# A change to a kernel

A Trainium2 kernel in raw Bass. Each change is traced through the code before it is run; then its result is given, and at the end why.

## The inputs

From the reference program:

~~~python
kernel_name = 'mk_adj_resnorm_d2_adj_r2_380c8d'
~~~

The reference program's inputs, by name, type and shape:

~~~text
x: float32 [2048, 512]
adj: float32 [2048, 2048]
L0_gnn_rel_pair_index: int32 [10000, 2]
L0_gnn_Wq: float32 [512, 512]
L0_gnn_bq: float32 [512]
L0_gnn_Wk: float32 [512, 512]
L0_gnn_bk: float32 [512]
L1_gnn_W_seq: float32 [512, 512]
L1_gnn_a1: float32 [32]
L1_gnn_a2: float32 [32]
L1_gnn_W_out: float32 [512, 512]
L1_gnn_b_out: float32 [512]
~~~

## The kernel

This version passes the check below. Parts that the changes do not touch are left out, as marked.

~~~python
from contextlib import ExitStack
import numpy as np
import concourse.bass as bass
from concourse import mybir
ALU = mybir.AluOpType
ACT = mybir.ActivationFunctionType
X = mybir.AxisListType.X
F32 = mybir.dt.float32
F16 = mybir.dt.float16
BF16 = mybir.dt.bfloat16
I32 = mybir.dt.int32
P = 128
class Stage:
    def __init__(self, sem, steps):
        self.sem, self.n, self.at = sem, len(steps), {s: i for i, s in enumerate(steps)}
    def after(self, turn, step):
        return turn * self.n + (self.at[step] + 1)
def two_layer_graph_attention(nc, x, adj, pairs, Wq, bq, Wk, bk, W_seq, a1, a2, W_out, b_out, out):
    N, D = x.shape
    E = pairs.shape[0]
    NB = N // P
    KT = D // P
# ... lines 23 to 36 left out
    SENT = 11
    AGAIN = ((0, 4), (4, 6), (6, 10), (10, 16))
    assert N * N < FAR < 2 ** 23
    with ExitStack() as ctx:
        def sb(name, shape, dt=F32):
            return ctx.enter_context(nc.sbuf_tensor(name, shape, dt))
        def sem(name):
            return ctx.enter_context(nc.semaphore(name))
# ... lines 45 to 56 left out
        arenaA = sb("arenaA", [P, NB * D])
# ... lines 58 to 63 left out
        ones = sb("ones", [P, P])
        before = sb("before", [P, P])
# ... lines 66 to 75 left out
        gid = sb("gid", [P, 1])
        nval = sb("nval", [P, 4])
        nvali = sb("nvali", [P, 1], I32)
        c8 = sb("c8", [P, 2, 8])
        c8i = sb("c8i", [P, 2, 8], I32)
        rhs8 = sb("rhs8", [P, 8, 2], F16)
        cur = sb("cur", [P, 13])
        attv = sb("attv", [P, 3, H0])
        tmp = sb("tmp", [P, 16])
        gate = sb("gate", [P, 6])
# ... lines 86 to 92 stand in the diff
        selfw = sb("selfw", [P, 2, NB])
        nbw = sb("nbw", [P, NB])
        lone = sb("lone", [P, 2, NB])
        mg = sb("mg", [P, H0])
        tg = sb("tg", [P, 9])
        wv = sb("wv", [P, 4])
        bias = sb("bias", [P, 2])
        stats = sb("stats", [P, NB, 6])
        mv = sb("mv", [P, NB, 2])
        rstd = sb("rstd", [P, 2, NB])
# ... lines 103 to 110 left out
        Wa = sb("Wa", [P, KT, 2, H1])
# ... lines 112 to 117 left out
        WT = part(arenaA, 0, [2, KT, D])
        xso = part(arenaA, 4096, [2, D])
        xsoT = part(arenaA, 5120, [2, KT, P])
# ... lines 121 to 130 left out
        ksb = part(arenaA, 5120, [D])
        prod = part(arenaA, 5632, [D])
# ... lines 133 to 142 left out
        Wraw = part(arenaC, 4096, [2, KT, D])
        ax = part(arenaC, 0, [NB, D])
        Wse = part(adjbuf, 14 * 1024, [KT, D])
        wtmp = part(adjbuf, 12 * 1024, [KT, H1, D1])
# ... lines 147 to 165 left out
        c_pr, c_w, c_b = sem("c_pr"), sem("c_w"), sem("c_b")
        c_x = [sem(f"c_x{q}") for q in range(4)]
        c_row = [sem("c_row0"), sem("c_row1")]
        c_av, c_we, c_a12 = sem("c_av"), sem("c_we"), sem("c_a12")
        masks, cleared, idx_made = sem("masks"), sem("cleared"), sem("idx_made")
        high_done, low_done = sem("high_done"), sem("low_done")
        w_turned, w_evac_a = sem("w_turned"), sem("w_evac_a")
        row_cast, row_turned, row_evac, row_listed = (sem(n) for n in ("row_cast", "row_turned", "row_evac", "row_listed"))
        row_sent = [sem("row_sent0"), sem("row_sent1")]
        ax_made, ax_saved = sem("ax_made"), sem("ax_saved")
        link_d = sem("link_d")
        off_made, nv_made = sem("off_made"), sem("nv_made")
        listed8, c_so = sem("listed8"), sem("c_so")
        so_turned, so_evac, qk_made, k_saved = sem("so_turned"), sem("so_evac"), sem("qk_made"), sem("k_saved")
        rows_made, ue_made, u_saved = sem("rows_made"), sem("ue_made"), sem("u_saved")
        ex8_made, sums_made = sem("ex8_made"), sem("sums_made")
        scat_made, fast_done, pairs_ready = sem("scat_made"), sem("fast_done"), sem("pairs_ready")
        slow_link, slow_done, slow_wload = sem("slow_link"), sem("slow_done"), sem("slow_wload")
        a_gather, a_scatter = sem("a_gather"), sem("a_scatter")
        m_made, m_store, b_own, b_m = sem("m_made"), sem("m_store"), sem("b_own"), sem("b_m")
        w_made, w_store, c_gather = sem("w_made"), sem("w_store"), sem("c_gather")
        mx_made, e_made = sem("mx_made"), sem("e_made")
        again = [sem(f"again{q}") for q in range(4)]
        scaled, corr_made, summed = sem("scaled"), sem("corr_made"), sem("summed")
        var_made, root_made, x1_made = sem("var_made"), sem("root_made"), sem("x1_made")
        l1_load, wa_made = sem("l1_load"), sem("wa_made")
        x_turned, x_evac, seq_made, seq_saved, s12_saved = (
# ... lines 193 to 203 left out
        A_dve = Stage(sem("A_dve"), [f"hot{c}" for c in range(NCH)] + ["shift", "so", "idx", "prod", "red", "att",
# ... lines 205 to 227 left out
        cnt_made, cnt_summed, bad_made, bad_summed, flag_made = (
            sem(n) for n in ("cnt_made", "cnt_summed", "bad_made", "bad_summed", "flag_made"))
# ... lines 230 to 255 left out
        def bank(n, width=512):
            return ps[:, n, 0:width]
        RB = ps[:, 5:8, :].rearrange("p a b -> p (a b)")[:, 0:10 * P].rearrange("p (r e) -> p r e", r=10)
        R0 = ps[:, 6:8, :].rearrange("p a (r e) -> p (a r) e", e=P)
        NW = 2 * KT
# ... lines 261 to 267 left out
        def sent(b):
            return 16 * ((b - SENT) // 2 + 1)
# ... lines 270 to 273 left out
        Wx = part(stage, 0, [KT, 2, HC])
        xT = part(stage, 2304, [2, KT, P])
# ... lines 276 to 309 left out
        Wo = part(spare, 0, [KT, D])
        hT = part(spare, 2048, [2, KT, P])
# ... lines 312 to 320 left out
        def _(sp):
# ... lines 322 to 329 left out
            sp.dma_start(pr[:, 0:TC, :], pairs[0:TC * P, :].rearrange("(p t) c -> p t c", p=P)).then_inc(c_pr, 16)
            sp.dma_start(pr[0:TAIL, TC, :], pairs[TC * P:E, :]).then_inc(c_pr, 16)
            load_row(0)
            load_x(0)
            load_row(1)
            load_x(1)
            load_x(2)
            load_x(3)
            load_row(2)
            load_row(3)
# ... lines 340 to 347 stand in the diff
            def send_row(b):
                sp.wait_ge(row_cast, b + 1)
                if b == 12:
                    sp.wait_ge(wa_made, 2)
                sp.dma_start_transpose(adjT[:, b], arowh[:, b % 2, :]).then_inc(row_sent[b % 2], 16)
            for b in range(5, NB):
                load_row(b)
                if b - 2 >= SENT:
                    send_row(b - 2)
            send_row(NB - 2)
# ... lines 358 to 360 left out
            for k in range(KT - 1):
                load_wx(k, l1_load)
            send_row(NB - 1)
            load_wx(KT - 1, l1_load)
            sp.wait_ge(row_turned, 2 * SENT)
            for k in range(2):
                sp.wait_ge(row_sent[k], 16 * len(range(SENT + (k + SENT) % 2, NB, 2)))
# ... lines 368 to 374 left out
            with sp.If(P < count):
# ... lines 376 to 383 left out
                for k in range(KT):
# ... lines 385 to 387 left out
            with sp.If(misfit < 1):
                sp.dma_start(Wo, W_out.rearrange("(b p) d -> p b d", p=P)).then_inc(o_load, 16)
                sp.dma_start(bo, b_out.rearrange("(o d) -> o d", o=1).to_broadcast([P, D])).then_inc(o_load, 16)
# ... lines 391 to 395 left out
            with sp.If(0 < misfit):
# ... lines 397 to 402 left out
                sp.dma_start(eB[:, 0, :], etab[0, 0:1, :].to_broadcast([P, N])).then_inc(c_eb, 16)
                sp.dma_start(eB[:, 1, :], etab[1, 0:1, :].to_broadcast([P, N])).then_inc(c_eb, 16)
                with sp.Fori(1, H1) as h:
                    sp.wait_ge(L_dve.sem, L_dve.after(h - 1, f"t2_{NB - 1}"))
                    sp.dma_start(eB[:, 0, :], etab[0, bass.ds(h, 1), :].to_broadcast([P, N])).then_inc(c_eb, 16)
                    sp.dma_start(eB[:, 1, :], etab[1, bass.ds(h, 1), :].to_broadcast([P, N])).then_inc(c_eb, 16)
                sp.wait_ge(L_dve.sem, L_dve.n * H1)
                sp.dma_start(Wo, W_out.rearrange("(b p) d -> p b d", p=P)).then_inc(o_load, 16)
                sp.dma_start(bo, b_out.rearrange("(o d) -> o d", o=1).to_broadcast([P, D])).then_inc(o_load, 16)
# ... lines 412 to 417 left out
        def _(pool):
            g = nc.gpsimd
            g.memset(ident[:], 0.0).then_inc(masks, 1)
            g.memset(ones[:], 1.0).then_inc(masks, 1)
# ... lines 422 to 432 left out
            g.affine_select(out=before[:], in_=ones[:], compare_op=ALU.is_gt, fill=0.0, base=0,
                            pattern=[[-1, P]], channel_multiplier=1).then_inc(masks, 1)
            g.affine_select(out=below[:], in_=ones[:], compare_op=ALU.is_gt, fill=0.0, base=0,
# ... lines 436 to 448 left out
            def pass_gate(k, stage, step):
                g.tensor_tensor(gate[:, k:k + 1], ones[:, 0:1], ones[:, 1:2], ALU.mult).then_inc(stage.sem, 1)
# ... lines 451 to 522 left out
        def _(pe):
            t = nc.tensor
            pe.wait_ge(masks, 11)
            def turn_rows(b):
                pe.wait_ge(row_cast, b + 1)
                if b >= 2:
                    pe.wait_ge(row_evac, 2 * (b - 1))
                for j in range(NB):
                    ins = t.transpose(turn_banks(b)[:, j, :], arowh[:, b % 2, j * P:(j + 1) * P], identh[:])
                    if j % 8 == 7:
                        ins.then_inc(row_turned, 1)
            def multiply(b, lo, hi):
                if lo == 0 and b < SENT:
                    pe.wait_ge(row_evac, 2 * (b + 1))
                if lo == 0 and b >= SENT:
                    pe.wait_ge(row_sent[b % 2], sent(b))
                if lo == 0:
                    if b >= 2:
                        pe.wait_ge(ax_saved, b - 1)
                for j in range(lo, hi):
                    if b == 0:
                        pe.wait_ge(low_done, j + 1)
                    for w in range(2):
                        ins = t.matmul(bank(4 + b % 2), adjT[:, b, j, :], xsplit[:, w, j, :],
                                       start=(j == 0 and w == 0), stop=(j == NB - 1 and w == 1))
                if hi == NB:
                    ins.then_inc(ax_made, 1)
            def turn_weights():
                pe.wait_ge(c_w, 32)
                for g in range(NW):
                    if g >= 2:
                        pe.wait_ge(w_evac_a, g - 1)
                    for n in range(4):
                        ins = t.transpose(bank(6 + g % 2)[:, n * P:(n + 1) * P],
                                          Wraw[:, g // KT, n, (g % KT) * P:(g % KT + 1) * P], ident[:])
                    ins.then_inc(w_turned, 1)
            def pair_offsets():
# ... lines 560 to 562 left out
                t.matmul(ps[:, 6, 1:2], ones[:], nval[:, 1:2], start=True, stop=True).then_inc(off_made, 1)
            def pair_list():
                pe.wait_ge(pair_step.sem, pair_step.after(0, "hot8"))
                for k in range(8):
                    ins = t.matmul(ps[:, 7, 0:2], ohot8[:, k, :], rhs8[:, k, :], start=(k == 0), stop=(k == 7))
                ins.then_inc(listed8, 1)
            def pair_turn():
                pe.wait_ge(c_so, 32)
                for w in range(2):
                    for k in range(KT):
# ... lines 573 to 585 stand in the diff
                flat = diag.rearrange("p r e -> p (r e)")
                for to, k in ((6, 0), (7, 512), (0, 1024)):
                    n = min(512, 10 * P - k)
                    t.matmul(ps[:, to, 0:n], ones[:], flat[:, k:k + n], start=True, stop=True)
                pe.wait_ge(ue_made, 1)
                t.transpose(ps[:, 1, 0:P], Ue[:], ident[:]).then_inc(rows_made, 1)
            def pair_sums():
                pe.wait_ge(cnt_made, 1)
                pe.wait_ge(u_saved, 1)
                t.matmul(ps[:, 1, 144:160], Up[:], deg[:, 2, :], start=True, stop=True)
                pe.wait_ge(pair_step.sem, pair_step.after(0, "akeep"))
                t.matmul(ps[:, 1, 128:137], pmat[:, 0, :], curS[:], start=True, stop=True).then_inc(sums_made, 1)
            def pair_scatter():
                pe.wait_ge(pair_step.sem, pair_step.after(0, "vsel"))
                t.matmul(ps[:, 1, 192:240], Ue[:], vsel[:].rearrange("p c b -> p (c b)"), start=True,
                         stop=True).then_inc(scat_made, 1)
            def count_rows():
# ... lines 603 to 635 stand in the diff
                    pe.wait_ge(D_.sem, D_.after(u, f"hot{c}"))
                    for tt in range(c * CH, min(T, (c + 1) * CH)):
                        ins = t.matmul(ps[:, 0, 0:2], ohot[:, c % 2, tt - c * CH, :], prh[:, tt, :],
                                       start=(tt == 0), stop=(tt == T - 1))
                    ins.then_inc(M_.sem, 1)
                pe.wait_ge(a_gather, 32 * (u + 1))
                for w in range(2):
                    for k in range(KT):
                        ins = t.transpose(ps[:, 1 + w, k * P:(k + 1) * P], xso[:, w, k * P:(k + 1) * P], ident[:])
                ins.then_inc(M_.sem, 1)
                pe.wait_ge(S_.sem, S_.after(u, "xT1"))
                for w in range(2):
                    for k in range(KT):
                        t.matmul(bank(3 + w), xsoT[:, w, k, :], WT[:, w, k, :], start=(k == 0), stop=False)
                    ins = t.matmul(bank(3 + w), ones[0:1, :], bqk[0:1, w, :], start=False, stop=True)
# ... lines 651 to 653 left out
                for k in range(0, 10 * P, 512):
                    n = min(512, 10 * P - k)
                    ins = t.matmul(ps[:, 5 + k // 512, 0:n], ones[:], flat[:, k:k + n], start=True, stop=True)
# ... lines 657 to 668 left out
            def loop_c(u):
                pe.wait_ge(C_dve.sem, C_dve.after(u, "wx"))
                for b in range(NB):
                    if b >= 8:
                        pe.wait_ge(C_dve.sem, C_dve.after(u, f"add{b - 8}"))
                    t.matmul(bank(b % 8), wide[:, b * P:(b + 1) * P], xso[:, 0, :],
                             start=True, stop=True).then_inc(C_pe.sem, 1)
            def pe_many_pairs(count):
                pe.wait_ge(fast_done, 1)
                pe.wait_ge(ax_saved, NB)
                every_tile(pe, loop_a, count)
                every_tile(pe, loop_b, count)
# ... lines 681 to 686 stand in the diff
                                   start=False, stop=(w == 1), skip_group_check=True)
                ins.then_inc(corr_made, 1)
            def turn_x1(b):
                pe.wait_ge(x1_made, b + 1)
                if b >= 2:
                    pe.wait_ge(x_evac, b - 1)
                for k in range(KT):
                    ins = t.transpose(bank(b % 2)[:, k * P:(k + 1) * P], x1[:, b, k * P:(k + 1) * P], ident[:])
                ins.then_inc(x_turned, 1)
            def make_seq(b):
                pe.wait_ge(x_evac, b + 1)
                for s in range(2):
# ... lines 699 to 701 left out
                    for k in range(KT):
                        ins = t.matmul(half_bank(n), xT[:, b % 2, k, :], Wx[:, k, s, :], start=(k == 0),
                                       stop=(k == KT - 1))
# ... lines 705 to 719 left out
            def turn_hidden(b):
                if b >= 2:
                    pe.wait_ge(h_evac, b - 1)
                for k in range(KT):
                    ins = t.transpose(bank(4 + b % 2)[:, k * P:(k + 1) * P], hid[:, b, k * P:(k + 1) * P], ident[:])
                ins.then_inc(h_turned, 1)
            def project(b):
# ... lines 727 to 730 left out
                for k in range(KT):
                    ins = t.matmul(bank(6 + b % 2), hT[:, b % 2, k, :], Wo[:, k, :], start=False, stop=(k == KT - 1),
# ... lines 733 to 744 left out
                    for j in range(NB):
                        pe.wait_ge(L_dve.sem, L_dve.after(h, f"p_{j}"))
                        for b in range(NB):
                            ins = t.matmul(ps[:, b // 8, (b % 8) * (D1 + 1):(b % 8 + 1) * (D1 + 1)],
                                           p_buf[:, j % 2, b * P:(b + 1) * P], seqh[:, j, :],
                                           start=(j == 0 and b % 8 == 0), stop=(j == NB - 1), skip_group_check=True)
                        ins.then_inc(L_pe.sem, 1)
            def pe_sum_flags():
                pe.wait_ge(bad_made, 1)
                t.matmul(ps[:, 3, 64:65], ones[:], bad[:, 3:4], start=True, stop=True).then_inc(bad_summed, 1)
# ... lines 755 to 766 stand in the diff
                make_seq(0)
                turn_x1(1)
                for b in range(1, NB):
                    if b + 2 < NB:
                        correct(b + 2)
                    if b + 1 < NB:
                        turn_x1(b + 1)
                    make_seq(b)
                    spread_keys(b - 1)
                spread_keys(NB - 1)
# ... lines 777 to 780 left out
                t.matmul(ps[:, 7, 0:H1], ones[0:H1, :], gm[0:H1, 1, :], start=True, stop=True).then_inc(g_all, 1)
# ... lines 782 to 784 left out
            def pe_second_layer():
                misfit = misfits(pe)
                with pe.If(misfit < 1):
                    for b in range(NB):
# ... lines 789 to 798 left out
                        for k in range(KE):
                            pe.wait_ge(e_mul, b * KE + k + 1)
                            t.matmul(bank(2 + b % 2), ehot[:, b % 2, k, :], G[:, b % GR, k, 0:D],
# ... lines 802 to 810 left out
                        turn_hidden(b)
                        project(b)
                with pe.If(0 < misfit):
                    pe_dense()
                    pe.wait_ge(L_dve.sem, L_dve.n * H1)
                    open_bank(6)
                    open_bank(7)
                    for b in range(NB):
                        turn_hidden(b)
                        project(b)
# ... lines 821 to 831 stand in the diff
        def _(act):
            s = nc.scalar
            def cast_row(b):
                act.wait_ge(c_row[b % 2], 16 * (b // 2 + 1))
                if b >= 2:
                    if b - 2 < SENT:
                        act.wait_ge(row_turned, 2 * (b - 1))
                    else:
                        act.wait_ge(row_sent[b % 2], sent(b - 2))
                    act.wait_ge(row_listed, b - 1)
                s.activation(arowh[:, b % 2, :], arow[:, b % 2, :], ACT.Identity,
                             accum_out=deg[:, 0, b:b + 1]).then_inc(row_cast, 1)
            def high(b):
                s.copy(xsplit[:, 0, b, :], x_in[:, b, :]).then_inc(high_done, 1)
            def save_turned(b):
                for k in range(2):
                    act.wait_ge(row_turned, 2 * b + k + 1)
                    s.copy(adjT[:, b, 8 * k:8 * k + 8, :], turn_banks(b)[:, 8 * k:8 * k + 8, :]).then_inc(row_evac, 1)
            def save_ax(b):
                act.wait_ge(ax_made, b + 1)
                s.copy(ax[:, b, :], bank(4 + b % 2)).then_inc(ax_saved, 1)
            cast_row(0)
            for q in range(4):
                act.wait_ge(c_x[q], 16)
                for b in range(4 * q, 4 * q + 4):
                    high(b)
                if q == 0:
                    save_turned(0)
                if q == 1:
                    cast_row(1)
            save_turned(1)
            cast_row(2)
# ... lines 864 to 872 stand in the diff
                if b < SENT:
                    save_turned(b)
                save_ax(b - 2)
                if b == 3:
                    for g in range(NW):
                        act.wait_ge(w_turned, g + 1)
                        s.copy(WT[:, g // KT, g % KT, :], bank(6 + g % 2)).then_inc(w_evac_a, 1)
                if b == 13:
                    act.wait_ge(so_turned, 1)
                    for w in range(2):
                        s.copy(xsoT[:, w].rearrange("p k e -> p (k e)"), bank(6 + w)).then_inc(so_evac, 1)
            def last_rows():
                for b in (NB - 2, NB - 1):
                    block_step(b)
                act.wait_ge(pair_step.sem, pair_step.after(0, "mx8"))
                s.activation(pe8[:, 3, :], pe8[:, 2, :], ACT.Exp).then_inc(ex8_made, 1)
                s.activation(pe8[:, 4, :], pe8[:, 0, :], ACT.Exp, scale=-1.0).then_inc(ex8_made, 1)
# ... lines 890 to 896 stand in the diff
                act.wait_ge(A_pe.sem, A_pe.after(u, "turn"))
                for w in range(2):
                    s.copy(xsoT[:, w].rearrange("p k e -> p (k e)"), bank(1 + w)).then_inc(A_act.sem, 1)
                act.wait_ge(A_pe.sem, A_pe.after(u, "qk"))
                s.copy(ksbm, bank(4)).then_inc(A_act.sem, 1)
            def loop_b(u):
# ... lines 903 to 908 stand in the diff
                act.wait_ge(mx_made, 1)
                s.activation(rt[:, 1], rt[:, 0], ACT.Exp, scale=-1.0).then_inc(e_made, 1)
                s.activation(rt[:, 2], rt[:, 0], ACT.Exp, scale=-1.0, bias=bias[:, 0:1]).then_inc(e_made, 1)
                act.wait_ge(slow_wload, 16 * (KT + 1))
            def scale_x(b):
                for q, (lo, hi) in enumerate(AGAIN):
                    if b == lo:
                        act.wait_ge(again[q], 16)
                if b >= 2:
                    act.wait_ge(summed, b - 1)
                s.activation(bank(4 + b % 2), x_again(b), ACT.Identity,
                             scale=selfw[:, 1, b:b + 1]).then_inc(scaled, 1)
            def root(b):
                act.wait_ge(var_made, b + 1)
                s.activation(rstd[:, 0, b:b + 1], mv[:, b, 1:2], ACT.Sqrt, bias=bias[:, 1:2]).then_inc(root_made, 1)
            def save_xT(b):
# ... lines 925 to 927 left out
                s.copy(xT[:, b % 2].rearrange("p k e -> p (k e)"), bank(b % 2)).then_inc(x_evac, 1)
            def save_seq(b):
                for k in range(2):
                    n = 2 * b + k
                    act.wait_ge(seq_made, n + 1)
                    s.copy(seq[:, b, k * D // 2:(k + 1) * D // 2], half_bank(n)[:, 0:D // 2]).then_inc(seq_saved, 1)
                    s.copy(s12[:, b, k, :], half_bank(n)[:, D // 2:D // 2 + H1]).then_inc(s12_saved, 1)
            def save_keys(b):
# ... lines 936 to 940 left out
                s.copy(kbuf[:, b % 8].rearrange("p k c -> p (k c)"), ps[:, 7, 0:KE * KW]).then_inc(keys_saved, 1)
            def copy_turned(b):
# ... lines 943 to 945 left out
                s.copy(hT[:, b % 2].rearrange("p k e -> p (k e)"), bank(4 + b % 2)).then_inc(h_evac, 1)
            def lay_bias(b):
# ... lines 948 to 952 left out
                s.copy(bank(6 + b % 2), bo).then_inc(bias_laid, 1)
            def elu_part(b, measured=0):
# ... lines 955 to 959 left out
                s.activation(zt[:, b % 2, :], bank(6 + b % 2), ACT.Relu, scale=-1.0).then_inc(z_neg, 1)
                act.wait_ge(z_neg, b + 1)
                s.activation(ze[:, b % 2, :], zt[:, b % 2, :], ACT.Exp, scale=-1.0).then_inc(z_exp, 1)
            def spread_of(b):
                act.wait_ge(z_used, b + 1)
                s.activation(zt[:, b % 2, :], x1[:, b, :], ACT.Identity, accum_out=stats[:, b, 0:1]).then_inc(stat, 1)
                act.wait_ge(stat, 3 * b + 1)
                s.activation(mv[:, b, 0:1], stats[:, b, 0:1], ACT.Identity, scale=-1.0 / D).then_inc(stat, 1)
                act.wait_ge(stat, 3 * b + 2)
                s.activation(zt[:, b % 2, :], x1[:, b, :], ACT.Square, bias=mv[:, b, 0:1],
                             accum_out=mv[:, b, 1:2]).then_inc(stat, 1)
# ... lines 971 to 982 stand in the diff
                        scale_x(b + 3)
                    if b == 0:
                        save_xT(0)
                    if b + 1 < NB:
                        root(b + 1)
                    if b >= 1:
                        save_xT(b)
                    if b >= 1:
                        save_seq(b - 1)
                    if b >= 2:
                        save_keys(b - 2)
                save_seq(NB - 1)
                save_keys(NB - 2)
                save_keys(NB - 1)
            def act_second_layer():
# ... lines 998 to 1035 left out
                with act.If(0 < misfit):
# ... lines 1037 to 1041 left out
                    s.activation(EF[:, 3], z[:, 0], ACT.Exp, scale=SLOPE).then_inc(exps_made, 1)
                    for k in range(2):
                        act.wait_ge(s1_turned, k + 1)
                        s.copy(eT[0:H1, k, :], ps[0:H1, 0:4, :].rearrange("p a b -> p (a b)")).then_inc(s1_saved, 1)
                    for b in range(NB):
                        lay_bias(b)
                        copy_turned(b)
                        elu_part(b)
                    last_roots(0, NB - 4, 2 * NB - 4)
                    last_roots(NB - 4, NB, 2 * NB)
            count = how_many(act)
# ... lines 1053 to 1063 stand in the diff
            v = nc.vector
            links, sp_args = [0], [0]
            def link(ins):
                links[0] += 1
                ins.then_inc(link_d, 1)
                dve.wait_ge(link_d, links[0])
            v.memset(cur[:], 0.0)
            v.memset(pr[:], 0).then_inc(cleared, 1)
            dve.wait_ge(c_pr, 32)
            link(v.tensor_copy(prf[:], pr[:]))
            v.scalar_tensor_tensor(aidx[:], prf[:, :, 0], float(N), prf[:, :, 1], ALU.mult, ALU.add).then_inc(idx_made, 1)
# ... lines 1075 to 1094 left out
            def score_weights(step):
                k = step // 2
                if step % 2 == 0:
                    link(v.tensor_tensor(wtmp.rearrange("p k h d -> p (k h) d"),
                                         Wse.rearrange("p k (h d) -> p (k h) d", h=H1),
                                         a12[:, k, :].unsqueeze(1).to_broadcast([P, KT * H1, D1]), ALU.mult))
# ... lines 1101 to 1117 left out
            def place_pairs():
# ... lines 1119 to 1122 left out
                v.tensor_tensor(ohot8, c8[:, 0, :].unsqueeze(2).to_broadcast([P, 8, P]),
                                iota[:, 0:P].unsqueeze(1).to_broadcast([P, 8, P]), ALU.is_equal).then_inc(pair_step.sem, 1)
            def fetch_pairs():
                dve.wait_ge(listed8, 1)
                link(v.tensor_scalar_add(cur[:, 0:2], ps[:, 7, 0:2], -1.0))
                v.tensor_scalar_max(curi[:], cur[:, 0:2], 0.0).then_inc(pair_step.sem, 1)
                dve.wait_ge(pair_step.sem, pair_step.after(0, "cur"))
                link(v.tensor_scalar(pint[:, 0:1], curi[:, 0:1], P - 1, None, ALU.bitwise_and))
                link(v.tensor_scalar(pint[:, 1:2], curi[:, 0:1], P.bit_length() - 1, None, ALU.arith_shift_right))
                link(v.tensor_copy(pe1[:, 0:2], pint[:]))
# ... lines 1133 to 1140 stand in the diff
                v.tensor_scalar(tmp[:, 2:3], cur[:, 0:1], 0.0, None, ALU.is_ge)
                v.scalar_tensor_tensor(rowsrc[:, 1:2], cur[:, 0:1], float(N), cur[:, 1:2], ALU.mult, ALU.add)
                link(v.tensor_scalar(rowsrc[:, 2:10], attv[:, 0, :], float(D0) ** -0.5, 0.0, ALU.mult, ALU.max))
                dve.wait_ge(row_cast, NB)
                v.tensor_tensor(diag, ident[:].unsqueeze(1).to_broadcast([P, 10, P]),
                                rowsrc[:].unsqueeze(2).to_broadcast([P, 10, P]), ALU.mult).then_inc(pair_step.sem, 1)
            def weigh_pairs():
                dve.wait_ge(rows_made, 1)
                same, dup, prior = pmat[:, 0, :], pmat[:, 1, :], pmat[:, 2, :]
                v.tensor_scalar(same, R0[:, 0, :], cur[:, 0:1], None, ALU.is_equal)
                link(v.scalar_tensor_tensor(dup, R0[:, 1, :], rowsrc[:, 1:2], before[:], ALU.is_equal, ALU.mult))
                v.tensor_tensor(prod8[:, 0:6], R0[:, 2:8, :], same.unsqueeze(1).to_broadcast([P, 6, P]), ALU.mult)
                link(v.tensor_tensor(prod8[:, 6:8], ps[:, 0, 0:2 * P].rearrange("p (r e) -> p r e", r=2),
                                     same.unsqueeze(1).to_broadcast([P, 2, P]), ALU.mult))
# ... lines 1155 to 1166 left out
            def lone_rows():
                dve.wait_ge(cnt_made, 1)
# ... lines 1169 to 1172 left out
            def share_pairs():
# ... lines 1174 to 1186 left out
                v.tensor_tensor(vsel[:], lead3[:].unsqueeze(2).to_broadcast([P, 3, NB]),
                                bsel[:].unsqueeze(1).to_broadcast([P, 3, NB]), ALU.mult).then_inc(pair_step.sem, 1)
# ... lines 1189 to 1193 left out
            def measure():
                dve.wait_ge(cnt_summed, 1)
                v.tensor_scalar_min(ek[:, :, 16], ps[:, 3, 0:NB], 2048.0)
                v.tensor_scalar_add(eend[:, 0, :], ps[:, 3, 0:NB], 0.5)
                v.tensor_reduce(bad[:, 0:1], over[:], X, ALU.max)
                v.tensor_reduce(bad[:, 1:2], deg[:, 2, :], X, ALU.max)
                link(v.tensor_reduce(bad[:, 2:3], ps[:, 3, NB:2 * NB], X, ALU.max))
                v.tensor_tensor(eend[:, 1, :], eend[:, 0, :], deg[:, 2, :], ALU.add)
                v.tensor_scalar(bad[:, 0:1], bad[:, 0:1], 0.0, None, ALU.is_gt)
                v.tensor_scalar(bad[:, 1:2], bad[:, 1:2], 16.0, None, ALU.is_gt)
                link(v.tensor_scalar(bad[:, 2:3], bad[:, 2:3], float(KE * P), None, ALU.is_gt))
                v.tensor_reduce(bad[:, 3:4], bad[:, 0:3], X, ALU.add).then_inc(bad_made, 1)
            def weigh_rows():
# ... lines 1207 to 1209 left out
                link(v.tensor_tensor(lone[:], lone[:], tmp[:].unsqueeze(1).to_broadcast([P, 2, NB]), ALU.mult))
# ... lines 1211 to 1232 left out
                        dve.wait_ge(c_a12, 32)
                    score_weights(b - 4)
            count_pairs()
            place_pairs()
            fetch_pairs()
            def last_rows():
                listing(NB - 3)
                listing(NB - 2)
                attend()
                listing(NB - 1)
# ... lines 1243 to 1250 stand in the diff
                dve.wait_ge(row_cast, NB)
                dve.wait_ge(row_listed, NB)
                v.tensor_tensor(deg[:, 2, :], deg[:, 0, :], deg[:, 1, :], ALU.subtract)
                v.tensor_tensor(mv[:, :, 0], deg[:, 0, :], deg[:, 1, :], ALU.subtract).then_inc(cnt_made, 1)
                v.tensor_scalar(wide0, iota[:], cur[:, 0:1], 1.0, ALU.subtract, ALU.is_equal)
            def at(rows, u):
                return rows[:, bass.ds(u, 1), :]
            def as_slot(tile):
                return tile[:].unsqueeze(1)
            def loop_a(u):
# ... lines 1261 to 1263 left out
                for c in range(NCH):
# ... lines 1265 to 1267 left out
                    v.tensor_tensor(ohot[:, c % 2, 0:n, :], pos[:, c * CH:c * CH + n].unsqueeze(2).to_broadcast([P, n, P]),
                                    iota[:, 0:P].unsqueeze(1).to_broadcast([P, n, P]), ALU.is_equal).then_inc(S.sem, 1)
# ... lines 1270 to 1276 left out
                v.tensor_tensor(prodm, bank(3), ksbm, ALU.mult).then_inc(S.sem, 1)
                own("prod")
# ... lines 1279 to 1285 left out
                v.tensor_tensor(diagm, ident[:].unsqueeze(1).to_broadcast([P, 10, P]),
                                rowsrc[:].unsqueeze(2).to_broadcast([P, 10, P]), ALU.mult).then_inc(S.sem, 1)
# ... lines 1288 to 1316 left out
                v.tensor_tensor(prod8m, RB[:, 2:10, :], same.unsqueeze(1).to_broadcast([P, H0, P]),
# ... lines 1318 to 1384 left out
            def loop_c(u):
# ... lines 1386 to 1403 left out
                for b in range(NB):
                    dve.wait_ge(C_pe.sem, C_pe.after(u, f"corr{b}"))
                    v.tensor_tensor(ax[:, b, :], ax[:, b, :], bank(b % 8), ALU.add).then_inc(S.sem, 1)
                own(f"add{NB - 1}")
                v.memset(wv[:, 3:4], 0.0).then_inc(S.sem, 1)
            def many_pairs(count):
# ... lines 1410 to 1424 left out
                dve.wait_ge(l1_load, 16 * KT)
                dve.wait_ge(ax_saved, NB)
# ... lines 1427 to 1436 left out
                tie(v.tensor_tensor(rt[:, 3], rt[:, 1], selfw[:, 1, :].unsqueeze(2).to_broadcast([P, NB, H0]), ALU.mult))
# ... lines 1438 to 1454 left out
                v.memset(xwh, 0.0)
                v.memset(wide0, 0.0).then_inc(slow_done, 1)
                dve.wait_ge(slow_done, 1)
            count = how_many(dve)
            both = links[0]
            with dve.If(P < count):
                last_rows()
                many_pairs(count)
            many_end, links[0] = links[0], both
            with dve.If(count < P + 1):
# ... lines 1465 to 1473 stand in the diff
                measure_rows(b)
            def measure_rows(b, link=link):
                link(v.bn_stats(stats[:, b, :], x1[:, b, :]))
                v.bn_aggr(mv[:, b, :], stats[:, b, :]).then_inc(var_made, 1)
            def norm_rows(b):
                dve.wait_ge(root_made, b + 1)
                link(v.reciprocal(rstd[:, 1, b:b + 1], rstd[:, 0, b:b + 1]))
                v.tensor_scalar(x1[:, b, :], x1[:, b, :], mv[:, b, 0:1], rstd[:, 1, b:b + 1], ALU.subtract,
                                ALU.mult).then_inc(x1_made, 1)
            def save_scores(b):
# ... lines 1484 to 1493 left out
            def pick_edges(c, link):
# ... lines 1495 to 1500 left out
                link(v.tensor_tensor(pick[:, 0], kiota.unsqueeze(1).to_broadcast([P, 4 * KE, 16]),
                                     spot[:, 0].unsqueeze(2).to_broadcast([P, 4 * KE, 16]), ALU.is_equal))
# ... lines 1503 to 1522 left out
            def add_elu(b, link=None):
                dve.wait_ge(z_exp, b + 1)
                v.scalar_tensor_tensor(zt2[:, b % 2, :], bank(6 + b % 2), 0.0, ze[:, b % 2, :], ALU.max, ALU.add).then_inc(z_sum, 1)
# ... lines 1526 to 1541 left out
            mB = M2[:].unsqueeze(1).to_broadcast([P, NB, H1])
# ... lines 1543 to 1551 left out
            def own_share(b):
# ... lines 1553 to 1556 left out
                v.tensor_tensor(by_head(bank(2 + b % 2)), by_head(seq[:, b, :]),
                                selfp[:, b].unsqueeze(2).to_broadcast([P, H1, D1]), ALU.mult).then_inc(e_own, 1)
            def finish(b):
# ... lines 1560 to 1567 left out
                v.tensor_tensor(by_head(hid[:, b, :]), by_head(bank(2 + b % 2)),
                                sden[:, b % 2].unsqueeze(2).to_broadcast([P, H1, D1]), ALU.mult).then_inc(e_hid, 1)
# ... lines 1570 to 1577 left out
            def largest(c):
                rows = "p b (k h) -> p (b k) h"
                some = mxe[:, 4 * c:4 * c + 4]
                v.tensor_tensor(some.rearrange(rows, k=KE), s1e[:, 4 * c:4 * c + 4].rearrange(rows, k=KE),
                                M2[:].unsqueeze(1).to_broadcast([P, 4 * KE, H1]), ALU.add).then_inc(mxe_made, 1)
# ... lines 1583 to 1603 left out
            def sparse():
# ... lines 1605 to 1609 left out
                v.tensor_tensor(selfp, sa[:, 2], deg[:, 1, :].unsqueeze(2).to_broadcast([P, NB, H1]),
# ... lines 1611 to 1614 left out
                def one_hots(b):
                    v.tensor_tensor(ehot[:, b % 2], iota[:, 0:P].unsqueeze(1).to_broadcast([P, KE, P]),
                                    erow[:, b * KE:(b + 1) * KE].unsqueeze(2).to_broadcast([P, KE, P]),
                                    ALU.is_equal).then_inc(hot_made, 1)
                def weigh(b, lo, hi):
                    dve.wait_ge(e_exp, b + 1 + (b > 0 or lo > 0))
                    for k in range(lo, hi):
                        g3 = by_head(G[:, b % GR, k, 0:D])
                        v.tensor_tensor(g3, g3, G[:, b % GR, k, D:D + H1].unsqueeze(2).to_broadcast([P, H1, D1]),
# ... lines 1624 to 1658 left out
            def dense():
# ... lines 1660 to 1675 left out
                with dve.Fori(0, H1) as h:
# ... lines 1677 to 1699 left out
                    for a in range(2):
                        ins = v.tensor_tensor(hid[:, 8 * a:8 * a + 8, bass.ds(h * D1, D1)], O[:, a, :, 0:D1],
                                              rden[:, a, :].unsqueeze(2).to_broadcast([P, 8, D1]), ALU.mult)
# ... lines 1703 to 1739 left out
~~~

## The check

Each version is built for the chip and then run in the instruction-level simulator with its race detector on. The run must end, and the outputs must be finite and agree with the reference within bounds. A version can fail by a data race, a semaphore race, a deadlock, NaN or inf, wrong values, a read of memory that it has not written, or a refusal by the build. The simulator fills memory that was never written with NaN and refuses most reads of bytes that still belong to an earlier tile.

## Change 1, to the kernel above

~~~diff
--- before.py
+++ after.py
@@ -86,7 +86,7 @@
         curi = sb("curi", [P, 2], I32)
         cidx = sb("cidx", [P, 1], I32)
         winner = sb("winner", [P, 1])
-        bqk = sb("bqk", [1, 2, D])
+        bqk = sb("bqk", [P, 2, D])
         deg = sb("deg", [P, 3, NB])
         rowsrc = sb("rowsrc", [P, 10])
         curS = sb("curS", [P, 9])
@@ -340,8 +340,8 @@
             sp.dma_start(Wraw[:, 0], Wq.rearrange("(b p) d -> p b d", p=P)).then_inc(c_w, 16)
             sp.dma_start(Wraw[:, 1], Wk.rearrange("(b p) d -> p b d", p=P)).then_inc(c_w, 16)
             load_row(4)
-            sp.dma_start(bqk[:, 0, :], bq.rearrange("(o d) -> o d", o=1)).then_inc(c_b, 16)
-            sp.dma_start(bqk[:, 1, :], bk.rearrange("(o d) -> o d", o=1)).then_inc(c_b, 16)
+            sp.dma_start(bqk[:, 0, :], bq.rearrange("(o d) -> o d", o=1).to_broadcast([P, D])).then_inc(c_b, 16)
+            sp.dma_start(bqk[:, 1, :], bk.rearrange("(o d) -> o d", o=1).to_broadcast([P, D])).then_inc(c_b, 16)
             sp.dma_start(Wse, W_seq.rearrange("(b p) d -> p b d", p=P)).then_inc(c_we, 16)
             sp.dma_start(a12[:, 0, :], a1.rearrange("(o d) -> o d", o=1).to_broadcast([P, D1])).then_inc(c_a12, 16)
             sp.dma_start(a12[:, 1, :], a2.rearrange("(o d) -> o d", o=1).to_broadcast([P, D1])).then_inc(c_a12, 16)
@@ -573,13 +573,12 @@
                         ins = t.transpose(bank(6 + w)[:, k * P:(k + 1) * P], xso[:, w, k * P:(k + 1) * P], ident[:])
                 ins.then_inc(so_turned, 1)
             def pair_qk():
-                pe.wait_ge(so_evac, 2)
-                pe.wait_ge(c_b, 32)
                 for w in range(2):
+                    pe.wait_ge(so_evac, w + 1)
                     for k in range(KT):
-                        t.matmul(bank(6 + w), xsoT[:, w, k, :], WT[:, w, k, :], start=(k == 0), stop=False)
-                    ins = t.matmul(bank(6 + w), ones[0:1, :], bqk[0:1, w, :], start=False, stop=True)
-                ins.then_inc(qk_made, 1)
+                        ins = t.matmul(bank(6 + w), xsoT[:, w, k, :], WT[:, w, k, :], start=(k == 0),
+                                       stop=(k == KT - 1))
+                    ins.then_inc(qk_made, 1)
             def pair_rows():
                 pe.wait_ge(row_evac, 2 * SENT)
                 pe.wait_ge(pair_step.sem, pair_step.after(0, "diag"))
@@ -603,33 +602,32 @@
                 t.matmul(ps[:, 3, 0:NB], below[:], mv[:, :, 0], start=True, stop=True)
                 t.matmul(ps[:, 3, NB:2 * NB], ones[:], mv[:, :, 0], start=True, stop=True).then_inc(cnt_summed, 1)
             turn_rows(0)
-            for b in range(NB):
+            Q = NB // 4
+            for b in range(NB - 1):
+                multiply(b, 0, Q)
                 if b == 11:
-                    multiply(b, 0, NB // 4)
                     pair_offsets()
-                    multiply(b, NB // 4, NB // 2)
-                elif b < NB - 1:
-                    multiply(b, 0, NB // 2)
-                if b < NB - 1:
-                    if b + 1 < SENT:
-                        turn_rows(b + 1)
-                    if b == 11:
-                        pair_list()
-                    if b == 12:
-                        pair_turn()
-                    multiply(b, NB // 2, NB)
+                multiply(b, Q, 2 * Q)
+                if b + 1 < SENT:
+                    turn_rows(b + 1)
+                if b == 11:
+                    pair_list()
+                if b == 12:
+                    pair_turn()
+                if b == 13:
+                    pair_rows()
+                multiply(b, 2 * Q, 3 * Q)
+                if b == 12:
+                    pair_qk()
+                if b == 14:
+                    count_rows()
+                    pair_sums()
+                multiply(b, 3 * Q, NB)
                 if b == 2:
                     turn_weights()
-                if b == 12:
-                    pair_qk()
-                if b == 13:
-                    pair_rows()
-            multiply(NB - 1, 0, 4)
-            pair_sums()
-            count_rows()
-            multiply(NB - 1, 4, 14)
+            multiply(NB - 1, 0, Q)
             pair_scatter()
-            multiply(NB - 1, 14, NB)
+            multiply(NB - 1, Q, 3 * Q)
             def loop_a(u):
                 D_, M_, S_ = A_dve, A_pe, A_act
                 for c in range(NCH):
@@ -681,6 +679,8 @@
                 every_tile(pe, loop_c, count)
                 pe.wait_ge(slow_wload, 16 * (KT + 1))
             def correct(b):
+                if b == 0:
+                    pe.wait_ge(pairs_ready, 1)
                 pe.wait_ge(scaled, b + 1)
                 for w in range(2):
                     ins = t.matmul(bank(4 + b % 2), wide0[:, b * P:(b + 1) * P], xwh[:, w, :],
@@ -755,12 +755,9 @@
             def open_bank(k):
                 t.matmul(bank(k), identh[:], iota[:, 0:512], start=True, stop=True).then_inc(opened, 1)
             def pe_first_norm():
-                pe.wait_ge(pairs_ready, 1)
                 pe.wait_ge(flag_made, 1)
-                pe.wait_ge(ax_saved, NB)
-                correct(0)
+                turn_x1(0)
                 correct(1)
-                turn_x1(0)
                 pe.wait_ge(l1_load, 16 * KT)
                 pe.wait_ge(wa_made, 2)
                 correct(2)
@@ -821,11 +818,15 @@
             count = how_many(pe)
             with pe.If(count < P + 1):
                 pe_sum_flags()
+                correct(0)
+                multiply(NB - 1, 3 * Q, NB)
                 pe_first_norm()
                 pe_second_layer()
             with pe.If(P < count):
                 pe_sum_flags()
+                multiply(NB - 1, 3 * Q, NB)
                 pe_many_pairs(count)
+                correct(0)
                 pe_first_norm()
                 pe_second_layer()
         @block.scalar
@@ -864,9 +865,6 @@
             def block_step(b):
                 if b + 1 < NB:
                     cast_row(b + 1)
-                if b == 14:
-                    act.wait_ge(qk_made, 1)
-                    s.copy(ksb, bank(7)).then_inc(k_saved, 1)
                 if b == 15:
                     act.wait_ge(rows_made, 1)
                     s.copy(Up[:], ps[:, 1, 0:P]).then_inc(u_saved, 1)
@@ -890,7 +888,6 @@
                 s.activation(pe8[:, 5, :], pe8[:, 0, :], ACT.Exp, scale=-1.0, bias=bias[:, 0:1]).then_inc(ex8_made, 1)
                 s.activation(gate[:, 4:5], bias[:, 1:2], ACT.Sqrt)
                 save_ax(NB - 2)
-                save_ax(NB - 1)
             for b in range(2, NB - 2):
                 block_step(b)
             def loop_a(u):
@@ -903,6 +900,7 @@
                 act.wait_ge(B_dve.sem, B_dve.after(u, "cap"))
                 s.activation(attv[:, 1, :], attv[:, 0, :], ACT.Exp).then_inc(B_act.sem, 1)
             def act_many_pairs(count):
+                save_ax(NB - 1)
                 act.wait_ge(fast_done, 1)
                 every_tile(act, loop_a, count)
                 every_tile(act, loop_b, count)
@@ -971,12 +969,14 @@
             def last_roots(lo, hi, measured):
                 act.wait_ge(var_made, measured)
                 s.activation(rstd[:, 0, lo:hi], mv[:, lo:hi, 1], ACT.Sqrt, bias=bias[:, 1:2]).then_inc(last_root, 1)
-            def act_first_norm():
+            def act_first_norm(last_waits):
                 act.wait_ge(pairs_ready, 1)
+                scale_x(0)
+                root(0)
+                if last_waits:
+                    save_ax(NB - 1)
                 act.wait_ge(ax_saved, NB)
-                for b in range(2):
-                    scale_x(b)
-                root(0)
+                scale_x(1)
                 scale_x(2)
                 for b in range(NB):
                     if b + 3 < NB:
@@ -1053,11 +1053,11 @@
             with act.If(P < count):
                 last_rows()
                 act_many_pairs(count)
-                act_first_norm()
+                act_first_norm(False)
                 act_second_layer()
             with act.If(count < P + 1):
                 last_rows()
-                act_first_norm()
+                act_first_norm(True)
                 act_second_layer()
         @block.vector
         def _(dve):
@@ -1133,8 +1133,12 @@
                 v.tensor_scalar(Ue[:], iota[:, 0:P], pe1[:, 0:1], 1.0, ALU.subtract, ALU.is_equal).then_inc(ue_made, 1)
                 v.tensor_scalar(bsel[:], iota[:, 0:NB], pe1[:, 1:2], 1.0, ALU.subtract, ALU.is_equal)
             def attend():
-                dve.wait_ge(k_saved, 1)
-                link(v.tensor_tensor(prod, bank(6), ksb, ALU.mult))
+                dve.wait_ge(c_b, 32)
+                dve.wait_ge(qk_made, 1)
+                v.tensor_tensor(prod, bank(6), bqk[:, 0, :], ALU.add)
+                dve.wait_ge(qk_made, 2)
+                link(v.tensor_tensor(ksb, bank(7), bqk[:, 1, :], ALU.add))
+                link(v.tensor_tensor(prod, prod, ksb, ALU.mult))
                 link(v.tensor_reduce(attv[:, 0, :], prod.rearrange("p (h d) -> p h d", h=H0), X, ALU.add))
                 v.tensor_scalar_mul(cur[:, 2:2 + H0], attv[:, 0, :], float(D0) ** -0.5)
                 v.tensor_copy(rowsrc[:, 0:1], cur[:, 0:1])
@@ -1243,8 +1247,8 @@
                 all_listed()
                 weigh_pairs()
                 lone_rows()
+                measure()
                 share_pairs()
-                measure()
                 weigh_rows()
             def all_listed():
                 v.tensor_scalar_add(ek[:, :, 17], rowid[:, 0:1].to_broadcast([P, NB]), 1.0)
@@ -1465,9 +1469,9 @@
                 last_rows()
             assert links[0] == many_end
             v.tensor_copy(Wx[:, :, :, D // 2:HC], Wa[:]).then_inc(pairs_ready, 1)
-            dve.wait_ge(ax_saved, NB)
             def sum_rows(b):
                 dve.wait_ge(corr_made, b + 1)
+                dve.wait_ge(ax_saved, b + 1)
                 v.scalar_tensor_tensor(ax[:, b, :], ax[:, b, :], nbw[:, b:b + 1], bank(4 + b % 2),
                                        ALU.mult, ALU.add).then_inc(summed, 1)
                 dve.wait_ge(summed, b + 1)
~~~

### Trace

1. The hunks, in order.
   - `bqk` grows from one partition to P, and its two loads become broadcasts (`c_b`).
   - `pair_qk` loses its bias matmuls and its `c_b` wait, and now waits `so_evac` and raises `qk_made` once per `w` (banks 6 and 7).
   - The PE row loop is cut in quarters: `pair_rows` goes inside b=13, `count_rows` and `pair_sums` inside b=14, and row 15 stops at 3Q.
   - `correct(0)` gains the `pairs_ready` wait and is called before the last quarter of row 15, or after the many-pairs work. `pe_first_norm` loses two waits.
   - ACT drops the `ksb` copy and `k_saved`. `save_ax(15)` moves to `act_many_pairs` or `act_first_norm(last_waits)`.
   - DVE `attend` adds the biases itself into `prod` and `ksb`. `measure` precedes `share_pairs`. `sum_rows` waits `ax_saved` per block.

2. Bias memory. `bqk` is now [P, 2, D] and each load writes all partitions of one half. DVE waits `c_b` 32, the sum of both loads, before reading it. The visible slow path still reads `bqk[0:1, w, :]`, which stays valid. Extra space per partition is nil for an allocator that reserves a row's bytes on every partition.

3. Sizes for the arena. `WT = part(arenaA, 0, [2, KT, D])` is followed by `xso` at 4096, and `xso` of [2, D] by `xsoT` at 5120. With D = KT * 128, 2 * KT * D = 4096 gives KT = 4 and D = 512, and 4096 + 2 * 512 = 5120 agrees. `xsoT` of [2, 4, 128] therefore spans 5120 to 6143: w=0 is 5120 to 5631, and w=1 is 5632 to 6143. `ksb` sits at 5120 to 5631 and `prod` at 5632 to 6143. So `ksb` lies on `xsoT[:, 0]` and `prod` on `xsoT[:, 1]`.

4. `pair_qk` by hand. At w=0 PE waits `so_evac` 1, runs four matmuls reading `xsoT[:, 0]` into bank 6, and the last raises `qk_made` to 1. At w=1 it waits `so_evac` 2, runs four matmuls reading `xsoT[:, 1]` into bank 7, and raises `qk_made` to 2. Each bank is rewritten only after ACT's copy of that bank, so the PSUM side of this split is ordered.

5. `attend` by hand. DVE waits `c_b` 32 and `qk_made` 1, then issues `v.tensor_tensor(prod, bank(6), bqk[:, 0, :], ALU.add)`. This writes 5632 to 6143. Question: is anything of `xsoT[:, 1]` still in use? `qk_made` 1 comes from the last w=0 matmul. The w=1 matmuls that read 5632 to 6143 come later on PE and are announced only by `qk_made` 2, which DVE awaits after the write. ACT's second copy, which writes `xsoT[:, 1]` and raises `so_evac` to 2, is also not implied by `qk_made` 1, since PE had then seen only `so_evac` 1.

6. Could another wait on DVE cover step 5? `listing(14)` precedes `attend`; row 14's cast is `cast_row(14)`, which stands at the head of ACT's `block_step(13)`, before the two `so_evac` copies. The wait `row_cast` NB would cover the ACT copy but stands later in `attend`. The removed `k_saved` used to follow a single `qk_made` raised after both halves, so it covered both slabs. The bodies of the listings are left out; no printed line there depends on `qk_made` 2. The Trainium skill's overview states that the engines run in parallel and meet only through semaphores, so this pair has no order. The w=1 operand may also be overwritten with biased queries. The suspicion stands.

7. `ksb` in contrast is written after `qk_made` 2, when all w=0 and w=1 reads are done. `prod` times `ksb` follows a `link`, which also covers the earlier `prod` write on the same queue for an in-order completion.

8. Deadlock in the moved PE work. `pair_qk` inside b=12 needs `so_evac`, from `block_step(13)` after `save_ax(11)`; `ax_made` 12 is already up. `pair_rows` inside b=13 needs diag, which needs `row_cast` 16; `cast_row(15)` heads `block_step(14)` and needs row 13 sent and 14 listings, not the rest of b=13. `count_rows` and `pair_sums` inside b=14 need `cnt_made` and `u_saved`; `block_step(15)` copies `Up` after `rows_made`, already raised. No cycle is visible.

9. Tail. With few pairs, ACT runs `save_ax(14)`, then `scale_x(0)` into bank 4, then `root(0)`. PE runs `correct(0)` on bank 4, then row 15's last quarter on bank 5, raising `ax_made` 16. DVE `sum_rows(0)` needs `corr_made` 1 and `ax_saved` 1, so `var_made` 1 arrives and `root(0)` ends. `save_ax(15)` then empties bank 5 before `scale_x(1)` writes it. `turn_x1(0)` needs `x1_made` 1, which follows `root_made` 1. This closes.

10. `measure` before `share_pairs`: it waits `cnt_summed`, which PE raises in `count_rows` ahead of `pair_sums`. Bank 3 is read by DVE there; `pe_sum_flags` writes it only after `bad_made`, so that pair is ordered.

11. Weighing. Bias, tail and moved PE work are ordered by printed lines. The early `prod` write is unordered against PE's w=1 reads and ACT's w=1 copy of the same bytes on every schedule. The forecast is a race report on `arenaA`; wrong scores would be its secondary effect.

Verdict before the run: it fails with a data race (chance of passing: 4 in 100).

### Result

The version failed with a data race.

~~~text
RaceCondition: Single-core race (core 0)
WRITE(arenaA) without proper synchronization with prior op READ(arenaA) which is PE instruction #639, but this WRITE is only synchronized with PE instructions through #638.
Prior Instruction I-1761 :  PE Matmult wait:S[so_evac]>=2 out=[dt.float32@ps_set+3584:[[4096, 128], [1, 512]]] in=[dt.float32@arenaA_set+2048:[[8192, 128], [1, 512]], dt.float32@arenaA_set+5632:[[8192, 128], [1, 128]]] start_tensor_calc=True stop_tensor_calc=False tile_size=(128, 128) tile_position=(0, 0) 
Current Instruction I-8145 : DVE TensorTensor wait:S[qk_made]>=1 out=[dt.float32@arenaA_set+5632:[[8192, 128], [1, 512]]] in=[dt.float32@ps_set+3072:[[4096, 128], [1, 512]], dt.float32@bqk_set:[[1024, 128], [1, 512]]] op=AluOpType.add 
~~~

## Trying a fix

Step 5 found it: I-8145 writes arenaA+5632 after `qk_made` 1 (PE #638), unordered against w=1 read #639. Biased queries belong in `ksb`, keys in `prod` after `qk_made` 2. Separately, `count_rows`, now ahead of `pair_sums`, lost that function's `cnt_made` wait for `mv`; it needs its own.

~~~diff
--- before.py
+++ after.py
@@ -600,4 +600,5 @@
                          stop=True).then_inc(scat_made, 1)
             def count_rows():
+                pe.wait_ge(cnt_made, 1)
                 t.matmul(ps[:, 3, 0:NB], below[:], mv[:, :, 0], start=True, stop=True)
                 t.matmul(ps[:, 3, NB:2 * NB], ones[:], mv[:, :, 0], start=True, stop=True).then_inc(cnt_summed, 1)
@@ -1136,7 +1137,7 @@
                 dve.wait_ge(c_b, 32)
                 dve.wait_ge(qk_made, 1)
-                v.tensor_tensor(prod, bank(6), bqk[:, 0, :], ALU.add)
+                v.tensor_tensor(ksb, bank(6), bqk[:, 0, :], ALU.add)
                 dve.wait_ge(qk_made, 2)
-                link(v.tensor_tensor(ksb, bank(7), bqk[:, 1, :], ALU.add))
+                link(v.tensor_tensor(prod, bank(7), bqk[:, 1, :], ALU.add))
                 link(v.tensor_tensor(prod, prod, ksb, ALU.mult))
                 link(v.tensor_reduce(attv[:, 0, :], prod.rearrange("p (h d) -> p h d", h=H0), X, ALU.add))
~~~

The first write now lands on `xsoT[:, 0]`, whose four reads `qk_made` 1 announces; the second waits for all eight. The product is the same with its factors exchanged. The new PE wait needs `row_cast` 16 and `row_listed` 16, neither of which needs the rest of row 14, so it adds no cycle. The remaining risk is the earlier `correct(0)` and `sum_rows(0)`, whose `x1` and `x_again` places and loads are left out. Chance of passing: 77 in 100.

The patched version failed with a data race.

~~~text
RaceCondition: Single-core race (core 0)
WRITE(ps) without proper synchronization with prior op READ(ps) which is Activation instruction #84, but this WRITE is only synchronized with Activation instructions through #82.
Prior Instruction I-6208 : ACT TensorCopy wait:S[ax_made]>=15 out=[dt.float32@arenaC_set+7168:[[8192, 128], [1, 512]]] in=[dt.float32@ps_set+2048:[[4096, 128], [1, 512]]]  update:S[ax_saved]++1
Current Instruction I-6211 : ACT Activation wait:S[again0]>=16 out=[dt.float32@ps_set+2048:[[4096, 128], [1, 512]]] in=[dt.float32@halves_set:[[2048, 128], [1, 512]], 0, dt.float32@selfw_set+16:[[32, 128], [1, 1]], 0] func=ActivationFunctionType.Identity  update:S[scaled]++1
~~~

### A second try, on top of the first

The run shows the first fault gone: nothing on `arenaA` is reported, and another race that it hid now shows. I-6208 is `save_ax(14)`, ACT #84, reading bank 4 (`ps_set+2048`) and raising `ax_saved`. I-6211 is `scale_x(0)`, writing that bank after only `again0`; its ACT knowledge ends at #82. Both are on ACT, but queue order alone does not count as completion. The former `act.wait_ge(ax_saved, NB)` stood ahead of `scale_x(0)`; the change moved it behind `save_ax(NB - 1)`, so bank 4 lost its cover. `scale_x(0)` needs blocks 0 to 14 saved, a count of NB - 1. A wait for NB there would deadlock: `ax_made` 16 follows `correct(0)`, which needs `scaled` 1. Bank 5 keeps the NB wait before `scale_x(1)`.

~~~diff
--- before.py
+++ after.py
@@ -973,4 +973,5 @@
             def act_first_norm(last_waits):
                 act.wait_ge(pairs_ready, 1)
+                act.wait_ge(ax_saved, NB - 1)
                 scale_x(0)
                 root(0)
~~~

`ax_saved` 15 is raised by `save_ax(14)` itself, which precedes the wait on ACT and needs only `ax_made` 15 from row 14, so no cycle arises. With many pairs the count is already 16, and the extra increment follows the counted ones. Bank 4 is then free before `scale_x(0)`. The remaining risk is `sum_rows(0)` and `norm_rows(0)` writing `x1` during row 15's last quarter, since the placement of `x1` is not printed. Chance of passing: 80 in 100.

The patched version passed the check.

The last run confirms that the check passes with the three mends together; on a chip the patched version was not run. The patch cures the reported faults and keeps the first addition ahead of `qk_made` 2, so no overlap of the change is given up there. Two sentences of the second try need correcting. The wait for NB stood behind `save_ax(NB - 1)` before the change too; what changed is that `scale_x(0)` now runs ahead of both. `scale_x(0)` also stood behind `pairs_ready`, not only `again0`, but the report shows that neither wait covers the read in `save_ax(14)`. The new `cnt_made` wait was not tested alone. That `row_listed` 16 needs nothing later of row 14 rested on left-out listing bodies.

## Why change 1 failed

The rule comes from the first message and from the Trainium skill's overview: engines run in parallel, and unsynchronised access to the same memory is a real hazard. Before the change a single `qk_made` followed both halves, and `attend` waited `k_saved`, raised by ACT after that count. After it the first addition waits only for `qk_made` 1, while the w=1 matmuls may still read the bytes it writes. A chip could therefore be harmed: biased queries could replace the operand of the key product (not run).

The second fault has a like rule, which its message bears out: the check does not take ACT's own program order as completion of an earlier ACT compute instruction, so the write in `scale_x(0)` needs an explicit drain or a wait from which the end of the read in `save_ax(14)` follows. The count that the read raises gives one. Whether a chip would be harmed by this pair is not shown: both are ACT instructions in one in-order queue. Before the change the wait for all of `ax_saved` stood ahead of every `scale_x`.

The trace in hindsight. Step 5 decided the first race: `qk_made` 1 does not announce the w=1 reads.

Step 8 is false where it says "`count_rows` and `pair_sums` inside b=14 need `cnt_made`". In the failing version only `pair_sums` of the two waits for it, and `count_rows()` is called first, reading `mv[:, :, 0]`, which DVE writes with `cnt_made`. No printed wait orders that read. This is a likely further race, which no run reported; the patched version gives `count_rows` its own wait.

Step 11 says that "Bias, tail and moved PE work are ordered by printed lines". For the moved PE work that is false for the same reason. For the tail the second run refutes it: `save_ax(14)` and `scale_x(0)`, which step 9 lists one after the other, had only ACT's program order between them.

Step 6 rested partly on left-out listing bodies; the first message settles that doubt.

To carry over. When one completion count is split into per-half counts, check which aliased buffers the consumer overwrites after the first count and whether the second half still reads them. When two calls swap order, check which one carried the wait that protected both. When a wait moves down past a call, check what that call still needed from it, work on its own engine included.
